# A change to a kernel

A Trainium2 kernel in raw Bass. Each change is traced through the code before it is run; then its result is given, and at the end why.

## The inputs

From the reference program:

~~~python
kernel_name = 'mk_prb_d2_jaxref_r8_7fa0b8'
~~~

The reference program's inputs, by name, type and shape:

~~~text
L0_attn_x: float32 [8, 512, 128]
L0_attn_Wk: float32 [128, 128]
L0_attn_Wq: float32 [128, 128]
L0_attn_Wv: float32 [128, 128]
L0_attn_Wo: float32 [128, 128]
L0_attn_bo: float32 [128]
L0_attn_kln_w: float32 [8]
L0_attn_kln_b: float32 [8]
L0_attn_qln_w: float32 [8]
L0_attn_qln_b: float32 [8]
L0_ffn_norm_gamma: float32 [128]
L0_ffn_slot_norm_gamma: float32 [128]
L0_ffn_slot_embeds: float32 [8, 64, 128]
L0_ffn_w1: float32 [8, 128, 512]
L0_ffn_b1: float32 [8, 512]
L0_ffn_w2: float32 [8, 512, 128]
L0_ffn_b2: float32 [8, 128]
L1_attn_w_q12: float32 [128, 256]
L1_attn_w_k12: float32 [128, 256]
L1_attn_w_v: float32 [128, 128]
L1_attn_lambda_q1: float32 [128]
L1_attn_lambda_k1: float32 [128]
L1_attn_lambda_q2: float32 [128]
L1_attn_lambda_k2: float32 [128]
L1_ffn_ln1_weight: float32 [128]
L1_ffn_ln1_bias: float32 [128]
L1_ffn_ln2_weight: float32 [128]
L1_ffn_ln2_bias: float32 [128]
L1_ffn_qkv_weight: float32 [256, 128]
L1_ffn_proj_weight: float32 [128, 128]
L1_ffn_router_weight: float32 [128, 8]
L1_ffn_moe_w1: float32 [8, 128, 512]
L1_ffn_moe_w2: float32 [8, 512, 128]
~~~

## The kernel

This version passes the check below. Parts that the changes do not touch are left out, as marked.

~~~python
from contextlib import ExitStack
import concourse.bass as bass
from concourse import mybir
ALU = mybir.AluOpType
ACT = mybir.ActivationFunctionType
F32 = mybir.dt.float32
F32R = mybir.dt.float32r
BF16 = mybir.dt.bfloat16
I32 = mybir.dt.int32
X = mybir.AxisListType.X
P = 128
B, T, D = 8, 512, 128
NT = T // P
TILES = B * NT
H, HD = 16, 8
ES, EXP, SLOTS = 512, 8, 64
HID = 512
NJ = HID // P
EPS = 1e-5
NEG = -1.0e30
BIG = 3.0e38
PT_AT = (0, T, 2 * T - P, 3 * T - 3 * P)
KV, S1 = 8, 8
NA = TILES // 2
A_TURN_BANKS = (0, 1, 6, 7)
RW = D + 1
CAP = 1280
class Chain:
    def __init__(self, eng, sem):
        self.eng, self.sem, self.start, self.n, self.it, self.per = eng, sem, 0, 0, 0, 0
    def loop(self, it, per):
        self.start, self.n, self.it, self.per = self.start + self.n, 0, it, per
    def end_loop(self, times):
        assert self.n == self.per, (self.n, self.per)
        self.start, self.n, self.it, self.per = self.start + times * self.per, 0, 0, 0
    def link(self, ins):
        self.n += 1
        ins.then_inc(self.sem, 1)
        self.eng.wait_ge(self.sem, self.it * self.per + (self.start + self.n))
def at(half, par, per, n):
    return half * (2 * per) + (par * per + n)
G = 4
NG = H // G
SL = 32
class Rounds:
    def __init__(self, times, ahead, period, length, streams):
        items, self.early, self.period = [], set(), period
        for time, item in times:
            if time < ahead:
                time += length
                self.early.add(item)
            items.append((time, item))
        self.order = [item for _, item in sorted(items)]
        self.streams = {name: [x for x in self.order if belongs(x)] for name, belongs in streams.items()}
    def passed(self, stream, it, ahead, kind, g, i):
        item = (kind, g % self.period, i)
        names = self.streams[stream]
        back = ahead + g // self.period - (item in self.early)
        return it * len(names) + ((2 + back) * len(names) + names.index(item) + 1)
    def place_before(self, stream, item, step, first):
        names = self.streams[stream]
        n = names.index(item)
        if first:
            earlier = [x for x in names[n % step:n:step] if x in self.early]
            return (earlier[-1], False) if earlier else (None, False)
        if n >= step:
            return names[n - step], False
        return names[-1 - (len(names) - 1 - n) % step], True
    def value(self, stream, it, item, earlier):
        names = self.streams[stream]
        return it * len(names) + ((1 if earlier else 2) * len(names) + names.index(item) + 1)
class Skip:
    def __init__(self, rounds, eng, sem, stream, times=1):
        self.eng, self.sem, self.names, self.times = eng, sem, rounds.streams[stream], times
        self.early = rounds.early
        self.past(-len(self.names))
    def past(self, given):
        n = given
        while n < len(self.names) and (n < 0 or self.names[n] not in self.early):
            n += 1
        if n > given:
            if given > 0:
                self.eng.wait_ge(self.sem, self.times * (len(self.names) + given))
            self.eng.sem_inc(self.sem, self.times * (n - given))
    def after(self, item):
        self.past(self.names.index(item) + 1)
AHEAD = 16.2
PG = 2 * NG
def item_times():
    for g in range(PG):
        for i in range(8):
            yield 8 * g + i, ("q", g, i)
            yield 8 * g + i + 12.3, ("k", g, i)
        for kt in range(NT):
            yield 8 * g + 2 * kt + 14.9, ("m", g, kt)
            yield 8 * g + 2 * kt + 16.3, ("pv", g, kt)
        yield 8 * g - 11.2, ("K", g, 0)
        yield 8 * g - 4.8, ("Q", g, 0)
        yield 8 * g + 9.6, ("Z", g, 0)
        yield 8 * g + 22.4 + 16.3 - 15.5, ("O", g, 0)
        if g % NG == NG - 1:
            yield 8 * g + 24.0, ("A", g, 0)
            yield 8 * g + 28.0, ("W", g, 0)
B_ROUNDS = Rounds(item_times(), AHEAD, PG, 8 * PG, {
    "q": lambda x: x[0] == "q", "k": lambda x: x[0] == "k", "unit": lambda x: x[0] in "qk",
    "m": lambda x: x[0] == "m", "pv": lambda x: x[0] == "pv", "ot": lambda x: x[0] == "pv" and x[2] == NT - 1,
    "rows": lambda x: x[0] == "q" and x[2] == 7, "misc": lambda x: x[0] in "KQZOAW",
    "K0": lambda x: x[0] == "K" and x[1] % NG == 0, "K1": lambda x: x[0] == "K" and x[1] % NG == 1,
    "K2": lambda x: x[0] == "K" and x[1] % NG == 2, "K3": lambda x: x[0] == "K" and x[1] % NG == 3})
EARLY = B_ROUNDS.early
def pair_of_banks(unit):
    return B_ROUNDS.streams["unit"].index(unit) % 3
def c_item_times():
    for b in range(2):
        t0 = 8 * b
        yield t0 - 4.0, ("g", b, 0)
        yield t0 - 2.3, ("x", b, 0)
        for u in range(8):
            yield t0 + u, ("l", b, u)
            if u >= 4:
                yield t0 + u + 1.8, ("c", b, u)
            yield t0 + u + (2.4 if u < 4 else 3.1), ("u", b, u)
        yield t0 + 11.4, ("s", b, 0)
C_ROUNDS = Rounds(c_item_times(), 3.45, 2, 16, {
# ... lines 125 to 127 left out
C_TURN_BANKS = (0, 1, 7)
LAMBDA_INIT = 0.8
DSCALE = float(D) ** -0.25
# ... lines 131 to 151 left out
D_ROUNDS = Rounds(d_item_times(), 4.1, 2, 16, {
    "y": lambda x: x[0] == "y", "misc": lambda x: x[0] in "YPV", "s": lambda x: x[0] == "s",
    "c": lambda x: x[0] == "c", "T": lambda x: x[0] == "T", "w": lambda x: x[0] == "w", "o": lambda x: x[0] == "o"})
def g_item_times():
    for e in range(2):
        for c, (turn, hidden, output) in enumerate(((-2.5, 0, 2), (-1.5, 1, 4), (-0.8, 3, 5))):
            yield 6 * e + turn, ("t", e, c)
            yield 6 * e + hidden, ("h", e, c)
            yield 6 * e + output, ("y", e, c)
G_ROUNDS = Rounds(g_item_times(), 0, 2, 12, {
    "t": lambda x: x[0] == "t", "h": lambda x: x[0] == "h", "y": lambda x: x[0] == "y"})
FQ = 4
SEEN = ((0, 3, 4, 7), (1, 2, 5, 6))
def build(nc, x_in, wqkv_in, wo_in, bo_in, qlnw_in, qlnb_in, klnw_in, klnb_in, gam_in, sgam_in, slots_in,
# ... lines 166 to 168 left out
    with ctx:
        def sb(name, shape, dt=F32, at=None):
            return (at or ctx).enter_context(nc.sbuf_tensor(name, shape, dt))
        def sem(name):
            return ctx.enter_context(nc.semaphore(name))
        pair01 = [ctx.enter_context(nc.psum_tensor(f"banks{i}", [P, 2, 512], F32)) for i in range(4)]
# ... lines 175 to 184 left out
        bo = sb("bo", [P, D])
        eps = sb("eps", [P, 1])
        turns = sem("turns")
# ... lines 188 to 195 left out
        qkv = sb("qkv", [P, TILES, 3 * D], at=memQ)
# ... lines 197 to 211 left out
        memB = ctx.enter_context(ExitStack())
        Bm = lambda name, shape, dt=F32: sb("B_" + name, shape, dt, at=memB)
        identb = Bm("identb", [P, P], BF16)
        mask_q, mask_k = Bm("mask_q", [P, P], BF16), Bm("mask_k", [P, P])
        lnw, lnb = Bm("lnw", [P, 2, D]), Bm("lnb", [P, 2, D])
        ln8 = Bm("ln8", [P, 4, HD])
        n1 = Bm("n1", [P, NT, D])
        qs, ks = Bm("qs", [P, 2, NT, H * SL], F32R), Bm("ks", [P, 2, NT, H * SL], F32R)
        vp = Bm("vp", [P, 2, NT, H * SL])
# ... lines 221 to 224 left out
        pt = Bm("pt", [P, G, NT * (NT + 1) // 2 * P])
# ... lines 226 to 230 left out
        B_ks, B_qs, B_v, B_bo = sem("B_k_split"), sem("B_q_split"), sem("B_v_padded"), sem("B_bo_added")
        B_mf, B_me = sem("B_misc_full"), sem("B_misc_empty")
        B_kp = [sem(f"B_kp{i}") for i in range(NG)]
        B_s1, B_mx, B_m = sem("B_scores_q"), sem("B_max"), sem("B_max_in_q")
        B_s2, B_ex = sem("B_scores_k"), sem("B_exp")
        B_md, B_pv, B_ot = sem("B_masked"), sem("B_pv"), sem("B_o_in_sbuf")
# ... lines 237 to 239 left out
        C = lambda name, shape, dt=F32: sb("C_" + name, shape, dt, at=memC)
# ... lines 241 to 275 left out
        C_st, C_op, C_os = [sem("C_staged_even"), sem("C_staged_odd")], sem("C_out_psum"), sem("C_out_sbuf")
        C_crs = sem("C_sums_inverted")
        memC.close()
        comb_dram = nc.dram_tensor("comb_dram", (B, P, 4 * T), F32, kind="Internal").ap()
# ... lines 280 to 354 left out
        CT = CAP // P
        CHUNKS = ((0, 4), (4, 4), (8, 2))
# ... lines 357 to 367 left out
        back = Fm("back", [P, 2, 2, NT, D])
# ... lines 369 to 372 left out
        rows_dram = nc.dram_tensor("rows_dram", (EXP * CAP, RW), F32, kind="Internal").ap()
        y_dram = nc.dram_tensor("y_dram", (2 * B * T, D), F32, kind="Internal").ap()
        block = ctx.enter_context(nc.Block())
        @block.sync
        def _(sp):
# ... lines 378 to 388 left out
            def expert_weights(pr, par):
                sp.dma_start(w1[:, par, :], w1_in[bass.ds(pr * (2 * P) + par * P, P), :]).then_inc(C_w[par], 16)
                sp.dma_start(w2[:, par, :, :], w2_in[bass.ds(pr * (2 * HID) + par * HID, HID), :].rearrange(
                    "(j p) d -> p j d", p=P)).then_inc(C_w[par], 16)
# ... lines 393 to 406 left out
            with sp.Fori(0, B // 2) as hb:
                for par in range(2):
                    sp.wait_ge(C_op, at(hb, par, NT, NT))
                    sp.dma_start(cst[:, par, :, :].rearrange("p m n -> p (m n)"),
                                 comb_dram[bass.ds(hb * 2 + par, 1)].squeeze(0)).then_inc(C_st[par], 16)
            sp.wait_ge(B_const, 1)
            def spread_keys(it, first):
                skips = [Skip(B_ROUNDS, sp, B_kp[g], f"K{g}", 64) for g in range(NG)] if first else None
                for item in B_ROUNDS.streams["misc"]:
                    kind, g, _ = item
                    if kind != "K" or (first and item not in EARLY):
                        continue
                    sp.wait_ge(B_me, B_ROUNDS.passed("misc", it, item in EARLY, kind, g, 0))
                    for r in range(G):
                        rows = slice(SL * r, SL * r + SL)
                        sp.dma_start(kp[rows, g % NG, r, :].bitcast(F32), kt_[rows, g % 2, :].bitcast(F32)
                                     ).then_inc(B_kp[g % NG], 16)
                    if first:
                        skips[g % NG].after(item)
            spread_keys(-1, True)
            with sp.Fori(0, B // 2) as it:
                spread_keys(it, False)
            for g in range(NG):
                sp.wait_ge(B_kp[g], 64 * 2 * (B // 2 + 2))
            sp.sem_inc(B_end, 1)
            sp.wait_ge(B_end, 5)
            sp.dma_start(lnc[:], lnc_in).then_inc(D_ln, 16)
# ... lines 434 to 449 left out
            def load_weights(pr, par):
                sp.dma_start(gw1[:, par, :], mw1_in[bass.ds(pr * (2 * P) + par * P, P), :]).then_inc(G_w[par], 16)
                sp.dma_start(gw2[:, par, :, :], mw2_in[bass.ds(pr * (2 * HID) + par * HID, HID), :].rearrange(
                    "(j p) d -> p j d", p=P)).then_inc(G_w[par], 16)
            def load_rows(pr, par):
                sp.dma_start(xe[:, par, :, :], rows_dram[bass.ds(pr * (2 * CAP) + par * CAP, CAP), :].rearrange(
                    "(p n) d -> p n d", p=P)).then_inc(G_x[par], 16)
# ... lines 457 to 485 left out
        def _(pool):
# ... lines 487 to 494 left out
                pool.wait_ge(C_cw[par], 16 * (B // 2) + 16)
            own.link(g.tensor_copy(identb[:], ident[:]))
            own.link(g.memset(mask_q[:], 0.0))
            own.link(g.memset(mask_k[:], 1.0))
            own.link(g.affine_select(out=mask_q[:], in_=mask_q[:], compare_op=ALU.is_ge, fill=NEG, base=0,
                                     pattern=[[-1, P]], channel_multiplier=1))
            own.link(g.affine_select(out=mask_k[:], in_=mask_k[:], compare_op=ALU.is_ge, fill=0.0, base=0,
                                     pattern=[[1, P]], channel_multiplier=-1))
            g.memset(qs[:].bitcast(F32), 0.0)
            own.link(g.memset(ks[:].bitcast(F32), 0.0))
            own.link(g.memset(vp[:], 0.0))
# ... lines 506 to 513 left out
                own.link(g.tensor_scalar(lnb[:, n].rearrange("p (h c) -> p h c", c=HD), ln8[:, 2 + n:3 + n, :].broadcast_to([P, H, HD]),
                                         float(HD) ** -0.5 if n == 0 else 1.0, 0.0, ALU.mult, ALU.add))
            pool.wait_ge(B_const, 1)
            with pool.Fori(0, B // 2) as hb:
                own.loop(hb, 2 * 8)
                for par in range(2):
                    i0 = hb * (2 * NT) + par * NT
                    g_last = NG * par + NG - 1 - PG
                    for n, padded, ready in ((1, ks, B_ks), (0, qs, B_qs)):
                        pool.wait_ge(B_mf, B_ROUNDS.passed("misc", hb, False, "KZ"[1 - n], g_last, 0))
                        pool.sem_inc(turns, 1)
                        src = qkv[:, bass.ds(i0, NT), n * D:(n + 1) * D].rearrange("p t (h c) -> p t h c", c=HD)
                        dst = padded[:, par].rearrange("p t (h s) -> p (t h) s", s=SL)
                        if n == 0:
                            g.memset(dst[:, :, 3 * HD:3 * HD + 2].bitcast(F32), 0.0)
                        own.link(g.tensor_tensor(n1[:].rearrange("p t (h c) -> p t h c", c=HD), src,
                                                 rst8[:, bass.ds(i0, NT), n * H:(n + 1) * H].unsqueeze(3)
                                                 .broadcast_to([P, NT, H, HD]), ALU.mult))
                        own.link(g.tensor_tensor(n1[:], n1[:], lnw[:, n].unsqueeze(1).broadcast_to([P, NT, D]), ALU.mult))
                        own.link(g.tensor_tensor(n1[:], n1[:], lnb[:, n].unsqueeze(1).broadcast_to([P, NT, D]), ALU.add))
                        flat = n1[:].rearrange("p t (h c) -> p (t h) c", c=HD)
                        high = dst[:, :, 0:2 * HD] if n == 0 else dst.rearrange("p h (a c) -> p h a c", c=HD)[:, :, 0:3:2]
                        if n == 0:
                            high = high.rearrange("p h (a c) -> p h a c", a=2)
                        pool.sem_inc(turns, 1)
                        own.link(g.tensor_copy(high, flat.unsqueeze(2).broadcast_to([P, NT * H, 2, HD])))
                        low = dst[:, :, 2 * HD:3 * HD] if n == 0 else dst[:, :, HD:2 * HD]
                        g.tensor_tensor(low, flat, dst[:, :, 0:HD].bitcast(F32), ALU.subtract).then_inc(ready, 1)
                        pool.wait_ge(ready, hb * 2 + (par + 1))
                    pool.wait_ge(B_pv, B_ROUNDS.passed("pv", hb, False, "pv", g_last, NT - 1))
                    pool.sem_inc(turns, 1)
                    for t in range(NT):
                        ins = g.tensor_copy(vp[:, par, t, :].rearrange("p (h s) -> p h s", s=SL)[:, :, 0:HD],
                                            qkv[:, bass.ds(i0 + t, 1), 2 * D:3 * D].squeeze(1)
                                            .rearrange("p (h c) -> p h c", c=HD))
                    ins.then_inc(B_v, 1)
                    xb = x[:, bass.ds(i0, NT), :]
                    pool.wait_ge(C_os, TILES + 4)
                    g.tensor_tensor(xb, xb, bo[:].unsqueeze(1).broadcast_to([P, NT, D]), ALU.add).then_inc(B_bo, 1)
            own.end_loop(B // 2)
            for ready in (B_ks, B_qs, B_v):
                pool.wait_ge(ready, B)
                pool.sem_inc(ready, 2)
            pool.sem_inc(B_end, 1)
            pool.wait_ge(B_end, 5)
            pool.wait_ge(D_sd, 1)
# ... lines 560 to 572 left out
                    def at4(n):
                        return at(j, par, 4, n)
# ... lines 575 to 645 left out
        def _(dve):
# ... lines 647 to 713 left out
                    def wait(sem_, stream, *what):
                        dve.wait_ge(sem_, C_ROUNDS.passed(stream, it, ahead, *what))
# ... lines 716 to 761 left out
            with dve.Fori(0, B // 2) as hb:
                for par in range(2):
                    for t in range(NT):
                        i = hb * (2 * NT) + (par * NT + t)
                        xi = x[:, bass.ds(i, 1), :].squeeze(1)
                        dve.wait_ge(C_op, at(hb, par, NT, t + 1) + 2 * NT)
                        v.scalar_tensor_tensor(out=xi, in0=bank[t][:, 0:D], scalar=crs[:, bass.ds(i, 1)], in1=xi,
                                               op0=ALU.mult, op1=ALU.add).then_inc(C_os, 1)
            def dve_round(it, first):
                skips = {"q": Skip(B_ROUNDS, dve, B_mx, "q"), "m": Skip(B_ROUNDS, dve, B_md, "m"), "rows": Skip(B_ROUNDS, dve, B_m, "rows")} if first else None
                def max_q(item):
                    _, g, i = item
                    qt, hp = divmod(i, 2)
                    dve.wait_ge(B_s1, B_ROUNDS.passed("q", it, item in EARLY, "q", g, i))
                    v.tensor_reduce(mneg[:, g % 2, qt, 2 * hp:2 * hp + 2], banks2[pair_of_banks(item)][:, :, 0:(qt + 1) * P],
                                    X, ALU.max, negate=True).then_inc(B_mx, 1)
                def max_rows(item):
                    _, g, i = item
                    dve.wait_ge(B_mx, B_ROUNDS.passed("q", it, item in EARLY, "q", g, i))
                    rows = qs[:, g // NG, :, :].rearrange("p t (h s) -> p t h s", s=SL)[:, :, G * (g % NG):G * (g % NG) + G, :]
                    own.link(v.tensor_copy(rows[:, :, :, 3 * HD], mneg[:, g % 2, :, :]))
                    v.tensor_tensor(rows[:, :, :, 3 * HD + 1], mneg[:, g % 2, :, :],
                                    rows[:, :, :, 3 * HD].bitcast(F32), ALU.subtract).then_inc(B_m, 1)
                def masked(item):
                    _, g, kt = item
                    dve.wait_ge(B_ex, B_ROUNDS.passed("k", it, item in EARLY, "k", g, 2 * kt + 1))
                    w = pt[:, :, PT_AT[kt]:PT_AT[kt] + P]
                    v.scalar_tensor_tensor(out=w, in0=w, scalar=BIG, in1=mask_k[:].unsqueeze(1).broadcast_to([P, G, P]),
                                           op0=ALU.min, op1=ALU.mult).then_inc(B_md, 1)
                def normalise(g):
                    dve.wait_ge(B_mf, B_ROUNDS.passed("misc", it, False, "O", g, 0))
                    o = bank[6][:].rearrange("p (t h s) -> p t h s", t=NT, h=G)
                    own.link(v.reciprocal(orc[:], o[:, :, :, HD]))
                    if g % NG == 0:
                        dve.wait_ge(B_mf, B_ROUNDS.passed("misc", it, False, "A", g - 1, 0))
                    c0 = (g % NG) * G * HD
                    own.link(v.tensor_tensor(
                        atok[:, :, c0:c0 + G * HD].rearrange("p t (h c) -> p t h c", c=HD),
                        o[:, :, :, 0:HD], orc[:].unsqueeze(3).broadcast_to([P, NT, G, HD]), ALU.mult))
                    dve.sem_inc(B_me, 1)
                def residual(g):
                    dve.wait_ge(B_mf, B_ROUNDS.passed("misc", it, False, "W", g, 0))
                    dve.wait_ge(B_bo, at(it, g // NG, 1, 1))
                    xb = x[:, bass.ds(it * (2 * NT) + (g // NG) * NT, NT), :].rearrange("p t d -> p (t d)")
                    own.link(v.tensor_tensor(xb, bank[6][:], xb, ALU.add))
                    dve.sem_inc(B_me, 1)
                    i0 = it * (2 * NT) + (g // NG) * NT
                    for t in range(NT):
                        ins = v.bn_stats(bn6[:, t, :], x[:, bass.ds(i0 + t, 1), :].squeeze(1))
                    own.link(ins)
                    dve.sem_inc(turns, 1)
                    for t in range(NT):
                        ins = v.bn_aggr(mv[:, t, :], bn6[:, t, :])
                    own.link(ins)
                    own.link(v.tensor_copy(st[:, bass.ds(i0, NT), :], mv[:]))
                for item in B_ROUNDS.order:
                    kind, g, i = item
                    if first and item not in EARLY:
                        continue
                    if kind == "q":
                        max_q(item)
# ... lines 823 to 825 left out
                            max_rows(item)
                            if first:
                                skips["rows"].after(item)
                    elif kind == "m":
                        masked(item)
                        if first:
                            skips["m"].after(item)
                    elif kind == "O":
                        normalise(g)
                    elif kind == "W":
                        residual(g)
            dve_round(-1, True)
            with dve.Fori(0, B // 2) as it:
                own.loop(it, PG * 3 + 2 * 4)
                dve_round(it, False)
            own.end_loop(B // 2)
            dve.sem_inc(B_end, 1)
            v.tensor_copy(sd[:], st[:, 0:TILES, 1]).then_inc(D_var, 1)
            dve.wait_ge(D_sd, 1)
# ... lines 845 to 881 left out
                    def wait(sem_, stream, *what):
                        dve.wait_ge(sem_, D_ROUNDS.passed(stream, it, item in D_ROUNDS.early, *what))
# ... lines 884 to 987 left out
                    def wide(small):
                        return small.unsqueeze(2).broadcast_to([P, 2 * NT, EXP])
                    def best(src, top, one_hot):
                        own.link(v.tensor_reduce(top, src, X, ALU.max))
                        own.link(v.tensor_tensor(ra[:, h], src, wide(top), ALU.is_equal))
                        own.link(v.tensor_tensor(ra[:, h], ra[:, h], desc[:].unsqueeze(1).broadcast_to([P, 2 * NT, EXP]),
                                                 ALU.mult))
                        own.link(v.tensor_reduce(r3[:, h], ra[:, h], X, ALU.max))
                        own.link(v.tensor_tensor(one_hot, ra[:, h], wide(r3[:, h]), ALU.is_equal))
# ... lines 997 to 1089 left out
        def _(act):
# ... lines 1091 to 1126 left out
                    def wait(sem_, stream, *what):
                        act.wait_ge(sem_, C_ROUNDS.passed(stream, it, ahead, *what))
# ... lines 1129 to 1164 left out
            act.wait_ge(C_ps, 8 + 2)
            for n, w in enumerate((qlnw_in, klnw_in, qlnb_in, klnb_in)):
                act.dma_start(ln8[:, n, :], w.partition_broadcast(P)).then_inc(B_in, 16)
            def act_round(it, first):
                skips = {n: Skip(B_ROUNDS, act, s_, n) for n, s_ in (("k", B_ex), ("ot", B_ot), ("misc", B_me))} if first else None
                def turned(item, dst):
                    kind, g, _ = item
                    act.wait_ge(B_mf, B_ROUNDS.passed("misc", it, item in EARLY, kind, g, 0))
                    if kind == "K":
                        act.wait_ge(B_kp[(g - 2) % NG], 64 * B_ROUNDS.passed(f"K{(g - 2) % NG}", it, item in EARLY, "K", g - 2, 0))
                    a.copy(dst, bank[6][:]).then_inc(B_me, 1)
                def expo(item):
                    _, g, i = item
                    kt, hp = divmod(i, 2)
                    act.wait_ge(B_s2, B_ROUNDS.passed("k", it, item in EARLY, "k", g, i))
                    act.wait_ge(B_pv, B_ROUNDS.passed("pv", it, item in EARLY, "pv", g - 1, kt))
                    w = T - kt * P
                    a.activation(pt[:, 2 * hp:2 * hp + 2, PT_AT[kt]:PT_AT[kt] + w], banks2[pair_of_banks(item)][:, :, 0:w],
                                 ACT.Exp).then_inc(B_ex, 1)
                def out_T(item):
                    _, g, kt = item
                    act.wait_ge(B_pv, B_ROUNDS.passed("pv", it, item in EARLY, "pv", g, kt))
                    a.copy(ot[:, g % 2, :], bank[7][:]).then_inc(B_ot, 1)
                for item in B_ROUNDS.order:
                    kind, g, i = item
                    if first and item not in EARLY:
                        continue
                    if kind == "k":
                        expo(item)
                        if first:
                            skips["k"].after(item)
                    elif kind == "pv" and i == NT - 1:
                        out_T(item)
                        if first:
                            skips["ot"].after(item)
                    elif kind in ("K", "Q", "Z", "A"):
                        turned(item, {"K": kt_[:, g % 2, :], "Q": qt1[:, g % 2, :], "Z": qt2[:, g % 2, :], "A": aT[:]}[kind])
                        if first:
                            skips["misc"].after(item)
            act.wait_ge(C_os, TILES + 4)
            act_round(-1, True)
            with act.Fori(0, B // 2) as it:
                act_round(it, False)
            act.sem_inc(B_end, 1)
            act.wait_ge(B_end, 5)
            act.wait_ge(D_var, 1)
            a.activation(sd[:], sd[:], ACT.Sqrt, bias=eps[:, 0:1]).then_inc(D_sd, 1)
# ... lines 1212 to 1235 left out
                    def wait(sem_, stream, *what):
                        act.wait_ge(sem_, D_ROUNDS.passed(stream, it, item in D_ROUNDS.early, *what))
# ... lines 1238 to 1314 left out
        def _(pe):
# ... lines 1316 to 1347 left out
                    def wait(sem_, stream, *what):
                        pe.wait_ge(sem_, C_ROUNDS.passed(stream, it, ahead, *what))
# ... lines 1350 to 1425 left out
                                            eo[:, bass.ds(hb * 2 + par, 1), m, :].squeeze(1), start=(m == 0),
                                            stop=(m == 3))
                        ins.then_inc(C_op, 1)
            def pe_round(it, first):
                def batches(item):
                    return it * 2 + (2 * (item in EARLY) + item[1] // NG + 1)
                def free_banks(item):
                    before, earlier = B_ROUNDS.place_before("unit", item, 3, first)
                    if before:
                        pe.wait_ge(B_mx if before[0] == "q" else B_ex,
                                   B_ROUNDS.value(before[0], it, before, earlier))
                    return pair_of_banks(item)
                def scores_q(item):
                    _, g, i = item
                    qt, hp = divmod(i, 2)
                    ring = free_banks(item)
                    if i == 0:
                        pe.wait_ge(B_me, B_ROUNDS.passed("misc", it, item in EARLY, "Q", g, 0))
                        pe.wait_ge(B_kp[g % NG], 64 * B_ROUNDS.passed(f"K{g % NG}", it, item in EARLY, "K", g, 0))
                    for h in range(2):
                        dst = banks2[ring][:, h, 0:(qt + 1) * P]
                        t_.matmul(dst, qt1[:, g % 2, qt * P:(qt + 1) * P], kp[:, g % NG, 2 * hp + h, 0:(qt + 1) * P],
                                  start=True, stop=False)
                        ins = t_.matmul(banks2[ring][:, h, qt * P:(qt + 1) * P], identb[:], mask_q[:],
                                        start=False, stop=True)
                    ins.then_inc(B_s1, 1)
                def scores_k(item):
                    _, g, i = item
                    kt, hp = divmod(i, 2)
                    ring = free_banks(item)
                    if i == 0:
                        pe.wait_ge(B_me, B_ROUNDS.passed("misc", it, item in EARLY, "Z", g, 0))
                    for h in range(2):
                        dst = banks2[ring][:, h, 0:T - kt * P]
                        ins = t_.matmul(dst, kp[:, g % NG, 2 * hp + h, kt * P:(kt + 1) * P], qt2[:, g % 2, kt * P:T],
                                        start=True, stop=True)
                    ins.then_inc(B_s2, 1)
                def weigh_values(item):
# ... lines 1464 to 1469 left out
                    for r in range(G):
                        h = G * (g % NG) + r
                        ins = t_.matmul(bank[7][SL * r:SL * r + SL, kt * P:T],
                                        vp[:, g // NG, kt, SL * h:SL * h + SL],
                                        pt[:, r, PT_AT[kt]:PT_AT[kt] + T - kt * P], start=(kt == 0), stop=(kt == NT - 1))
                    ins.then_inc(B_pv, 1)
                def through_bank_6(item):
                    kind, g, _ = item
                    before, earlier = B_ROUNDS.place_before("misc", item, 1, first)
                    if before:
                        pe.wait_ge(B_me, B_ROUNDS.value("misc", it, before, earlier))
                    c0 = (g % NG) * P
                    if kind == "K":
                        if g % NG == 0:
                            pe.wait_ge(B_ks, batches(item))
                        blocks = [ks[:, g // NG, t, c0:c0 + P].bitcast(F32) for t in range(NT)]
                    elif kind in "QZ":
                        if kind == "Z":
                            pe.wait_ge(B_m, B_ROUNDS.passed("rows", it, item in EARLY, "q", g, 7))
                        elif g % NG == 0:
                            pe.wait_ge(B_qs, batches(item))
                        blocks = [qs[:, g // NG, t, c0:c0 + P].bitcast(F32) for t in range(NT)]
                    elif kind == "O":
                        pe.wait_ge(B_ot, B_ROUNDS.passed("ot", it, item in EARLY, "pv", g, NT - 1))
                        blocks = [ot[:, g % 2, t * P:(t + 1) * P] for t in range(NT)]
                    elif kind == "A":
                        blocks = [atok[:, t, :] for t in range(NT)]
                    for t in range(NT):
                        dst = bank[6][:, t * P:(t + 1) * P]
                        if kind == "W":
                            ins = t_.matmul(dst, aT[:, t * P:(t + 1) * P], wo[:], start=True, stop=True)
                        else:
                            ins = t_.transpose(dst, blocks[t], ident[:])
                    ins.then_inc(B_mf, 1)
                for item in B_ROUNDS.order:
                    kind, g, i = item
                    if first and item not in EARLY:
                        continue
                    if kind == "m":
                        continue
                    if kind == "q":
                        scores_q(item)
# ... lines 1512 to 1518 left out
                        skips["misc" if kind in "KQZOAW" else kind].after(item)
            pe.wait_ge(B_const, 1)
            pe_round(-1, True)
            with pe.Fori(0, B // 2) as it:
                pe_round(it, False)
            pe.sem_inc(B_end, 1)
            pe.wait_ge(D_ln, 16 * 2)
            pe.sem_inc(D_lt, 2)
            pe.sem_inc(D_gq, 4)
# ... lines 1528 to 1550 left out
                    def wait(sem_, stream, *what):
                        pe.wait_ge(sem_, D_ROUNDS.passed(stream, it, item in D_ROUNDS.early, *what))
# ... lines 1553 to 1716 left out
def kernel(**inputs):
    import numpy as np
    import concourse.bacc as bacc
    from concourse.bass_utils import run_bass_kernel_spmd
    nc = bacc.Bacc("TRN2", target_bir_lowering=False, num_devices=1)
    arrays = {k: np.ascontiguousarray(v) for k, v in host_args(inputs).items()}
    args = {k: nc.dram_tensor(k, v.shape, mybir.dt.from_np(v.dtype), kind="ExternalInput").ap()
            for k, v in arrays.items()}
    out = nc.dram_tensor("out", (B * T, D), F32, kind="ExternalOutput").ap()
    build(nc, *args.values(), out)
    r = run_bass_kernel_spmd(nc, [arrays], core_ids=[0])
    return r.results[0]["out"].reshape(B, T, D)
~~~

## The check

Each version is built for the chip and then run in the instruction-level simulator with its race detector on. The run must end, and the outputs must be finite and agree with the reference within bounds. A version can fail by a data race, a semaphore race, a deadlock, NaN or inf, wrong values, a read of memory that it has not written, or a refusal by the build. The simulator fills memory that was never written with NaN and refuses most reads of bytes that still belong to an earlier tile.

## Change 1, to the kernel above

~~~diff
--- before.py
+++ after.py
@@ -18,7 +18,6 @@
 NJ = HID // P
 EPS = 1e-5
 NEG = -1.0e30
-BIG = 3.0e38
 PT_AT = (0, T, 2 * T - P, 3 * T - 3 * P)
 KV, S1 = 8, 8
 NA = TILES // 2
@@ -84,7 +83,7 @@
             self.eng.sem_inc(self.sem, self.times * (n - given))
     def after(self, item):
         self.past(self.names.index(item) + 1)
-AHEAD = 16.2
+AHEAD = 16.5
 PG = 2 * NG
 def item_times():
     for g in range(PG):
@@ -93,14 +92,20 @@
             yield 8 * g + i + 12.3, ("k", g, i)
         for kt in range(NT):
             yield 8 * g + 2 * kt + 14.9, ("m", g, kt)
-            yield 8 * g + 2 * kt + 16.3, ("pv", g, kt)
+            yield 8 * g + 2 * kt + 16.9, ("pv", g, kt)
         yield 8 * g - 11.2, ("K", g, 0)
         yield 8 * g - 4.8, ("Q", g, 0)
         yield 8 * g + 9.6, ("Z", g, 0)
-        yield 8 * g + 22.4 + 16.3 - 15.5, ("O", g, 0)
+        yield 8 * g + 23.9, ("O", g, 0)
         if g % NG == NG - 1:
-            yield 8 * g + 24.0, ("A", g, 0)
+            yield 8 * g + 25.0, ("A", g, 0)
             yield 8 * g + 28.0, ("W", g, 0)
+    for b in range(PG // NG):
+        for n in range(5):
+            yield 8 * NG * b - 29.3 + 1.6 * n, ("nk", b, n)
+            yield 8 * NG * b - 21.3 + 1.6 * n, ("nq", b, n)
+        yield 8 * NG * b - 13.1, ("nv", b, 0)
+        yield 8 * NG * b - 11.1, ("nb", b, 0)
 B_ROUNDS = Rounds(item_times(), AHEAD, PG, 8 * PG, {
     "q": lambda x: x[0] == "q", "k": lambda x: x[0] == "k", "unit": lambda x: x[0] in "qk",
     "m": lambda x: x[0] == "m", "pv": lambda x: x[0] == "pv", "ot": lambda x: x[0] == "pv" and x[2] == NT - 1,
@@ -212,7 +217,7 @@
         memB = ctx.enter_context(ExitStack())
         Bm = lambda name, shape, dt=F32: sb("B_" + name, shape, dt, at=memB)
         identb = Bm("identb", [P, P], BF16)
-        mask_q, mask_k = Bm("mask_q", [P, P], BF16), Bm("mask_k", [P, P])
+        mask_q = Bm("mask_q", [P, P], BF16)
         lnw, lnb = Bm("lnw", [P, 2, D]), Bm("lnb", [P, 2, D])
         ln8 = Bm("ln8", [P, 4, HD])
         n1 = Bm("n1", [P, NT, D])
@@ -410,11 +415,11 @@
                     sp.dma_start(cst[:, par, :, :].rearrange("p m n -> p (m n)"),
                                  comb_dram[bass.ds(hb * 2 + par, 1)].squeeze(0)).then_inc(C_st[par], 16)
             sp.wait_ge(B_const, 1)
-            def spread_keys(it, first):
+            def spread_keys(it, first, last=False):
                 skips = [Skip(B_ROUNDS, sp, B_kp[g], f"K{g}", 64) for g in range(NG)] if first else None
                 for item in B_ROUNDS.streams["misc"]:
                     kind, g, _ = item
-                    if kind != "K" or (first and item not in EARLY):
+                    if kind != "K" or (first and item not in EARLY) or (last and item in EARLY):
                         continue
                     sp.wait_ge(B_me, B_ROUNDS.passed("misc", it, item in EARLY, kind, g, 0))
                     for r in range(G):
@@ -424,10 +429,11 @@
                     if first:
                         skips[g % NG].after(item)
             spread_keys(-1, True)
-            with sp.Fori(0, B // 2) as it:
+            with sp.Fori(0, B // 2 - 1) as it:
                 spread_keys(it, False)
+            spread_keys(B // 2 - 1, False, True)
             for g in range(NG):
-                sp.wait_ge(B_kp[g], 64 * 2 * (B // 2 + 2))
+                sp.wait_ge(B_kp[g], 64 * (2 * (B // 2 + 2) - 1))
             sp.sem_inc(B_end, 1)
             sp.wait_ge(B_end, 5)
             sp.dma_start(lnc[:], lnc_in).then_inc(D_ln, 16)
@@ -495,11 +501,8 @@
                 pool.wait_ge(C_cw[par], 16 * (B // 2) + 16)
             own.link(g.tensor_copy(identb[:], ident[:]))
             own.link(g.memset(mask_q[:], 0.0))
-            own.link(g.memset(mask_k[:], 1.0))
             own.link(g.affine_select(out=mask_q[:], in_=mask_q[:], compare_op=ALU.is_ge, fill=NEG, base=0,
                                      pattern=[[-1, P]], channel_multiplier=1))
-            own.link(g.affine_select(out=mask_k[:], in_=mask_k[:], compare_op=ALU.is_ge, fill=0.0, base=0,
-                                     pattern=[[1, P]], channel_multiplier=-1))
             g.memset(qs[:].bitcast(F32), 0.0)
             own.link(g.memset(ks[:].bitcast(F32), 0.0))
             own.link(g.memset(vp[:], 0.0))
@@ -514,46 +517,75 @@
                 own.link(g.tensor_scalar(lnb[:, n].rearrange("p (h c) -> p h c", c=HD), ln8[:, 2 + n:3 + n, :].broadcast_to([P, H, HD]),
                                          float(HD) ** -0.5 if n == 0 else 1.0, 0.0, ALU.mult, ALU.add))
             pool.wait_ge(B_const, 1)
-            with pool.Fori(0, B // 2) as hb:
-                own.loop(hb, 2 * 8)
-                for par in range(2):
-                    i0 = hb * (2 * NT) + par * NT
-                    g_last = NG * par + NG - 1 - PG
-                    for n, padded, ready in ((1, ks, B_ks), (0, qs, B_qs)):
-                        pool.wait_ge(B_mf, B_ROUNDS.passed("misc", hb, False, "KZ"[1 - n], g_last, 0))
+            pool.wait_ge(C_os, TILES + 4)
+            def pool_round(it, first, last=False):
+                skips = Skip(B_ROUNDS, pool, B_md, "m") if first else None
+                def masked(item):
+                    _, g_, kt = item
+                    pool.wait_ge(B_ex, B_ROUNDS.passed("k", it, item in EARLY, "k", g_, 2 * kt + 1))
+                    pool.sem_inc(turns, 1)
+                    w = pt[:, :, PT_AT[kt]:PT_AT[kt] + P]
+                    g.affine_select(out=w, in_=w, compare_op=ALU.is_ge, fill=0.0, base=0, pattern=[[0, G], [1, P]],
+                                    channel_multiplier=-1).then_inc(B_md, 1)
+                def normed(item, n, padded, ready):
+                    _, b, step = item
+                    ahead = item in EARLY
+                    i0 = (it + ahead) * (2 * NT) + b * NT
+                    dst = padded[:, b].rearrange("p t (h s) -> p (t h) s", s=SL)
+                    if step == 0:
+                        pool.wait_ge(B_mf, B_ROUNDS.passed("misc", it, ahead, "KZ"[1 - n], NG * b + NG - 1 - PG, 0))
                         pool.sem_inc(turns, 1)
-                        src = qkv[:, bass.ds(i0, NT), n * D:(n + 1) * D].rearrange("p t (h c) -> p t h c", c=HD)
-                        dst = padded[:, par].rearrange("p t (h s) -> p (t h) s", s=SL)
                         if n == 0:
                             g.memset(dst[:, :, 3 * HD:3 * HD + 2].bitcast(F32), 0.0)
+                        src = qkv[:, bass.ds(i0, NT), n * D:(n + 1) * D].rearrange("p t (h c) -> p t h c", c=HD)
                         own.link(g.tensor_tensor(n1[:].rearrange("p t (h c) -> p t h c", c=HD), src,
                                                  rst8[:, bass.ds(i0, NT), n * H:(n + 1) * H].unsqueeze(3)
                                                  .broadcast_to([P, NT, H, HD]), ALU.mult))
-                        own.link(g.tensor_tensor(n1[:], n1[:], lnw[:, n].unsqueeze(1).broadcast_to([P, NT, D]), ALU.mult))
-                        own.link(g.tensor_tensor(n1[:], n1[:], lnb[:, n].unsqueeze(1).broadcast_to([P, NT, D]), ALU.add))
+                    elif step < 3:
+                        own.link(g.tensor_tensor(n1[:], n1[:], (lnw, lnb)[step - 1][:, n].unsqueeze(1)
+                                                 .broadcast_to([P, NT, D]), (ALU.mult, ALU.add)[step - 1]))
+                    else:
                         flat = n1[:].rearrange("p t (h c) -> p (t h) c", c=HD)
-                        high = dst[:, :, 0:2 * HD] if n == 0 else dst.rearrange("p h (a c) -> p h a c", c=HD)[:, :, 0:3:2]
-                        if n == 0:
-                            high = high.rearrange("p h (a c) -> p h a c", a=2)
+                        if step == 3:
+                            high = dst[:, :, 0:2 * HD] if n == 0 else dst.rearrange("p h (a c) -> p h a c", c=HD)[:, :, 0:3:2]
+                            if n == 0:
+                                high = high.rearrange("p h (a c) -> p h a c", a=2)
+                            own.link(g.tensor_copy(high, flat.unsqueeze(2).broadcast_to([P, NT * H, 2, HD])))
+                        else:
+                            low = dst[:, :, 2 * HD:3 * HD] if n == 0 else dst[:, :, HD:2 * HD]
+                            g.tensor_tensor(low, flat, dst[:, :, 0:HD].bitcast(F32), ALU.subtract).then_inc(ready, 1)
+                            pool.wait_ge(ready, it * 2 + (2 * ahead + b + 1))
+                for item in B_ROUNDS.order:
+                    kind, b, n = item
+                    ahead = item in EARLY
+                    if kind not in ("m", "nk", "nq", "nv", "nb") or (first and not ahead) or (last and ahead):
+                        continue
+                    if kind == "m":
+                        masked(item)
+                        if first:
+                            skips.after(item)
+                    elif kind == "nk":
+                        normed(item, 1, ks, B_ks)
+                    elif kind == "nq":
+                        normed(item, 0, qs, B_qs)
+                    elif kind == "nv":
+                        pool.wait_ge(B_pv, B_ROUNDS.passed("pv", it, ahead, "pv", NG * b + NG - 1 - PG, NT - 1))
                         pool.sem_inc(turns, 1)
-                        own.link(g.tensor_copy(high, flat.unsqueeze(2).broadcast_to([P, NT * H, 2, HD])))
-                        low = dst[:, :, 2 * HD:3 * HD] if n == 0 else dst[:, :, HD:2 * HD]
-                        g.tensor_tensor(low, flat, dst[:, :, 0:HD].bitcast(F32), ALU.subtract).then_inc(ready, 1)
-                        pool.wait_ge(ready, hb * 2 + (par + 1))
-                    pool.wait_ge(B_pv, B_ROUNDS.passed("pv", hb, False, "pv", g_last, NT - 1))
-                    pool.sem_inc(turns, 1)
-                    for t in range(NT):
-                        ins = g.tensor_copy(vp[:, par, t, :].rearrange("p (h s) -> p h s", s=SL)[:, :, 0:HD],
-                                            qkv[:, bass.ds(i0 + t, 1), 2 * D:3 * D].squeeze(1)
-                                            .rearrange("p (h c) -> p h c", c=HD))
-                    ins.then_inc(B_v, 1)
-                    xb = x[:, bass.ds(i0, NT), :]
-                    pool.wait_ge(C_os, TILES + 4)
-                    g.tensor_tensor(xb, xb, bo[:].unsqueeze(1).broadcast_to([P, NT, D]), ALU.add).then_inc(B_bo, 1)
-            own.end_loop(B // 2)
-            for ready in (B_ks, B_qs, B_v):
-                pool.wait_ge(ready, B)
-                pool.sem_inc(ready, 2)
+                        i0 = (it + ahead) * (2 * NT) + b * NT
+                        for t in range(NT):
+                            ins = g.tensor_copy(vp[:, b, t, :].rearrange("p (h s) -> p h s", s=SL)[:, :, 0:HD],
+                                                qkv[:, bass.ds(i0 + t, 1), 2 * D:3 * D].squeeze(1)
+                                                .rearrange("p (h c) -> p h c", c=HD))
+                        ins.then_inc(B_v, 1)
+                    else:
+                        xb = x[:, bass.ds((it + ahead) * (2 * NT) + b * NT, NT), :]
+                        g.tensor_tensor(xb, xb, bo[:].unsqueeze(1).broadcast_to([P, NT, D]), ALU.add).then_inc(B_bo, 1)
+            pool_round(-1, True)
+            with pool.Fori(0, B // 2 - 1) as it:
+                own.loop(it, 2 * 2 * 4)
+                pool_round(it, False)
+            own.end_loop(B // 2 - 1)
+            pool_round(B // 2 - 1, False, True)
             pool.sem_inc(B_end, 1)
             pool.wait_ge(B_end, 5)
             pool.wait_ge(D_sd, 1)
@@ -767,8 +799,8 @@
                         dve.wait_ge(C_op, at(hb, par, NT, t + 1) + 2 * NT)
                         v.scalar_tensor_tensor(out=xi, in0=bank[t][:, 0:D], scalar=crs[:, bass.ds(i, 1)], in1=xi,
                                                op0=ALU.mult, op1=ALU.add).then_inc(C_os, 1)
-            def dve_round(it, first):
-                skips = {"q": Skip(B_ROUNDS, dve, B_mx, "q"), "m": Skip(B_ROUNDS, dve, B_md, "m"), "rows": Skip(B_ROUNDS, dve, B_m, "rows")} if first else None
+            def dve_round(it, first, last=False):
+                skips = {"q": Skip(B_ROUNDS, dve, B_mx, "q"), "rows": Skip(B_ROUNDS, dve, B_m, "rows")} if first else None
                 def max_q(item):
                     _, g, i = item
                     qt, hp = divmod(i, 2)
@@ -782,12 +814,6 @@
                     own.link(v.tensor_copy(rows[:, :, :, 3 * HD], mneg[:, g % 2, :, :]))
                     v.tensor_tensor(rows[:, :, :, 3 * HD + 1], mneg[:, g % 2, :, :],
                                     rows[:, :, :, 3 * HD].bitcast(F32), ALU.subtract).then_inc(B_m, 1)
-                def masked(item):
-                    _, g, kt = item
-                    dve.wait_ge(B_ex, B_ROUNDS.passed("k", it, item in EARLY, "k", g, 2 * kt + 1))
-                    w = pt[:, :, PT_AT[kt]:PT_AT[kt] + P]
-                    v.scalar_tensor_tensor(out=w, in0=w, scalar=BIG, in1=mask_k[:].unsqueeze(1).broadcast_to([P, G, P]),
-                                           op0=ALU.min, op1=ALU.mult).then_inc(B_md, 1)
                 def normalise(g):
                     dve.wait_ge(B_mf, B_ROUNDS.passed("misc", it, False, "O", g, 0))
                     o = bank[6][:].rearrange("p (t h s) -> p t h s", t=NT, h=G)
@@ -816,7 +842,7 @@
                     own.link(v.tensor_copy(st[:, bass.ds(i0, NT), :], mv[:]))
                 for item in B_ROUNDS.order:
                     kind, g, i = item
-                    if first and item not in EARLY:
+                    if (first and item not in EARLY) or (last and item in EARLY):
                         continue
                     if kind == "q":
                         max_q(item)
@@ -826,19 +852,16 @@
                             max_rows(item)
                             if first:
                                 skips["rows"].after(item)
-                    elif kind == "m":
-                        masked(item)
-                        if first:
-                            skips["m"].after(item)
                     elif kind == "O":
                         normalise(g)
                     elif kind == "W":
                         residual(g)
             dve_round(-1, True)
-            with dve.Fori(0, B // 2) as it:
+            with dve.Fori(0, B // 2 - 1) as it:
                 own.loop(it, PG * 3 + 2 * 4)
                 dve_round(it, False)
-            own.end_loop(B // 2)
+            own.end_loop(B // 2 - 1)
+            dve_round(B // 2 - 1, False, True)
             dve.sem_inc(B_end, 1)
             v.tensor_copy(sd[:], st[:, 0:TILES, 1]).then_inc(D_var, 1)
             dve.wait_ge(D_sd, 1)
@@ -1165,7 +1188,7 @@
             act.wait_ge(C_ps, 8 + 2)
             for n, w in enumerate((qlnw_in, klnw_in, qlnb_in, klnb_in)):
                 act.dma_start(ln8[:, n, :], w.partition_broadcast(P)).then_inc(B_in, 16)
-            def act_round(it, first):
+            def act_round(it, first, last=False):
                 skips = {n: Skip(B_ROUNDS, act, s_, n) for n, s_ in (("k", B_ex), ("ot", B_ot), ("misc", B_me))} if first else None
                 def turned(item, dst):
                     kind, g, _ = item
@@ -1187,7 +1210,7 @@
                     a.copy(ot[:, g % 2, :], bank[7][:]).then_inc(B_ot, 1)
                 for item in B_ROUNDS.order:
                     kind, g, i = item
-                    if first and item not in EARLY:
+                    if (first and item not in EARLY) or (last and item in EARLY):
                         continue
                     if kind == "k":
                         expo(item)
@@ -1203,8 +1226,9 @@
                             skips["misc"].after(item)
             act.wait_ge(C_os, TILES + 4)
             act_round(-1, True)
-            with act.Fori(0, B // 2) as it:
+            with act.Fori(0, B // 2 - 1) as it:
                 act_round(it, False)
+            act_round(B // 2 - 1, False, True)
             act.sem_inc(B_end, 1)
             act.wait_ge(B_end, 5)
             act.wait_ge(D_var, 1)
@@ -1426,7 +1450,7 @@
                                             eo[:, bass.ds(hb * 2 + par, 1), m, :].squeeze(1), start=(m == 0),
                                             stop=(m == 3))
                         ins.then_inc(C_op, 1)
-            def pe_round(it, first):
+            def pe_round(it, first, last=False):
                 def batches(item):
                     return it * 2 + (2 * (item in EARLY) + item[1] // NG + 1)
                 def free_banks(item):
@@ -1503,9 +1527,9 @@
                     ins.then_inc(B_mf, 1)
                 for item in B_ROUNDS.order:
                     kind, g, i = item
-                    if first and item not in EARLY:
+                    if (first and item not in EARLY) or (last and item in EARLY):
                         continue
-                    if kind == "m":
+                    if kind in ("m", "nk", "nq", "nv", "nb"):
                         continue
                     if kind == "q":
                         scores_q(item)
@@ -1519,8 +1543,9 @@
                         skips["misc" if kind in "KQZOAW" else kind].after(item)
             pe.wait_ge(B_const, 1)
             pe_round(-1, True)
-            with pe.Fori(0, B // 2) as it:
+            with pe.Fori(0, B // 2 - 1) as it:
                 pe_round(it, False)
+            pe_round(B // 2 - 1, False, True)
             pe.sem_inc(B_end, 1)
             pe.wait_ge(D_ln, 16 * 2)
             pe.sem_inc(D_lt, 2)
~~~

### Trace

1. Hunks in order.
- `BIG` is dropped. `AHEAD` goes 16.2 to 16.5. The times of `pv`, `O` and `A` move. New items `nk`, `nq`, `nv`, `nb` are added.
- `mask_k` goes from the allocation and from the Pool setup.
- SP `spread_keys`: new `last`, loop of 3 trips plus a final call, final wait on `B_kp` reduced by one item.
- Pool: the old batch loop becomes `pool_round`, with `masked` by `affine_select` on `pt`, and `normed`, values, bias as scheduled items. The closing `sem_inc(ready, 2)` goes.
- DVE: `masked` goes; `last`; 3 trips plus a last round.
- ACT and PE: the same `last` filter, 3 trips plus a last round.

2. New kinds and stream predicates. Does `x[0] in "KQZOAW"` or `in "qk"` catch `"nk"` or `"nq"`? Substring tests: `"nk"` is in neither string, nor is `"nq"`, `"nv"` or `"nb"`. Streams keep their members.

3. Early set, times below 16.5: q of g 0 and 1, `q2` i 0; k0 i 0 to 4 (16.3 now enters); m0 kt 0; K0 to K3, Q0 to Q2, Z0. Batch 0 of the new items is all early; batch 1 has nk (2.7 to 9.1) and nq steps 0 to 3 (10.7 to 15.5) early, while nq step 4 (17.1), nv and nb are not. Is `n1` overwritten between nq steps 3 and 4 of batch 1? Step 3 sits at 79.5, step 4 at 17.1 of the next round, and the next writer of `n1` is nk of batch 0 at 34.7. Closed.

4. `masked` on Pool. Operand `pt` is SBUF, legal for Pool. The predicate is j - p >= 0, fill 0, replacing the 1/0 mask of the same sense; an infinite exp above the diagonal is replaced rather than multiplied, so `BIG` has no remaining reader. Pool waits on `B_ex` for `2 * kt + 1`, and increments `B_md` on the instruction itself. The PE wait on `B_md` is in `weigh_values`, which is left out.

5. Pool chain: nk gives 4 links, nq 4, two batches: 16 = `2 * 2 * 4`. `end_loop(B // 2 - 1)` advances 48. In the last round links continue from there. `ready` waits: round -1, nk b0 waits -2 + 2 + 0 + 1 = 1, b1 waits 2; nq b1 step 4 in trip 0 waits 2; consistent with PE's `batches`.

6. Reuse waits in Pool. nk b0 waits on K3 with back 1 - 1 - 1 = -1; at it = -1 the value is idx + 1, met by the initial skip. nq b1 step 0 (74.7) waits on Z7 (65.6, same round), nv b0 (50.9) on pv3 kt 3 (46.9), nv b1 (18.9) on pv7 of the previous round. `nb` writes its own batch of `x` after one earlier `C_os` wait; `residual` waits `B_bo`. These close.

7. DVE chain: 8 rows + 16 in `normalise` + 8 in `residual` = 32 = `PG * 3 + 2 * 4`. SP: K0's stream holds 2 items; after round -1 the count is 4, three trips give 10, the last gives 11 = 2 * 6 - 1. Closed.

8. The last round skips early items, whose increments then never come. Does any remaining item wait for one of them? The PE line is `before, earlier = B_ROUNDS.place_before("misc", item, 1, first)` and then `pe.wait_ge(B_me, B_ROUNDS.value("misc", it, before, earlier))`. `place_before` with `first` false returns `names[n - step], False` whether or not that name is early, and receives no `last`.

9. The misc stream by hand: Z1 17.6, Q3 19.2, K4 20.8, O0 23.9, Z2 25.6, Q4 27.2, K5 28.8, O1 31.9, Z3 33.6, Q5 35.2, K6 36.8, O2 39.9, Z4 41.6, Q6 43.2, K7 44.8, O3 47.9, A3 49.0, Z5 49.6, Q7 51.2, W3 52.0, K0 52.8 (early, index 20), O4 55.9 (index 21). The length is 8 * 4 + 4 = 36. So O4's predecessor is K0.

10. The counter `B_me`. Round -1 leaves it at 2 * 36 = 72, counting skips. Three trips add 108: 180. In trip 0, K0 is executed, so O4 waits for 2 * 36 + 21 = 93 and gets it; a middle trip likewise. In the last call it = 3: O4 waits for 3 * 36 + 2 * 36 + 20 + 1 = 201. The increments before O4 are the 20 non-early items at indices 0 to 19: 200.

11. Can anything else bring the 201st? `turned` for K0 on ACT is excluded by `(last and item in EARLY)`. PE does not transpose K0 either. The next ACT misc item is Z6 (57.6), which waits on `B_mf` from a PE instruction after O4 in PE's program order. DVE's O4 waits on `B_mf` from O4 itself. SP and Pool only wait on `B_me` or do not touch it; a `Skip` on `B_me` exists only when `first`. Lines 1512 to 1518 of PE are left out, but they carry no changed line and follow the filter, and `through_bank_6` is printed whole. PE stops at O4 in the last round.

12. The same pattern in banks 0 to 5: `free_banks` for k6 i 5 (65.3) has predecessors q0_1 (65), k6_4 (64.3), q0_0 (64). Its third-back item is q0_0, early. q's stream has 64 items, q0_0 at index 47. It would want `B_mx` at 5 * 64 + 48 = 368, while DVE stops at 320 + 47 = 367. A second stall, later than O4.

13. Did the earlier version have this? Its loop ran all `B // 2` trips with the early items included, so K0 and q0_0 were also executed in the final trip and every count was met. Removing those items removed their increments, but not the waits that count them. Pool's `sem_inc(ready, 2)`, by contrast, was rightly no longer needed, as PE has no early batch to wait for.

14. Consequence: PE never reaches `pe.sem_inc(B_end, 1)`; DVE waits for `B_mf` of O4, ACT for Z6, and the others at `B_end` >= 5.

15. Weighing. The rescheduled Pool work closes on the printed lines, with `B_md`'s reader unseen. The missing `B_me` increment of K0 is certain on every schedule, in the last round, short by exactly one (200 against 201); the `B_mx` shortage stands behind it. The forecast is a hang with PE waiting at O4 of the final round.

Verdict before the run: it deadlocks (chance of passing: 4 in 100).

### Result

The version deadlocked.

~~~text
DeadlockException: Deadlock detected!
simulate(): machine quiescent with 6 timeline(s) still parked — deadlock:
  Core 0: ACT waits for PE, PE waits for ACT.
  The program has branches, so an instruction said to be still to come may never run.
  Core 0: ACT is stuck at I-6846 (EventSemaphore, just before kernel.py:1205): B_scores_k (Sem139) is 359 and must be >= 360. PE I-10150 (Matmult, kernel.py:1484) would add 1, but comes 11 instructions after I-10136, where PE is stuck; 19 more instructions would add to it.
  Core 0: PE is stuck at I-10136 (EventSemaphore, just before kernel.py:1526): B_misc_empty (Sem131) is 200 and must be >= 201. ACT I-6852 (TensorCopy, kernel.py:1198) would add 1, but comes 4 instructions after I-6846, where ACT is stuck; 7 more instructions would add to it.
  Core 0: PL is stuck at I-1048 (EventSemaphore, just before kernel.py:528): B_exp (Sem140) is 359 and must be >= 361. ACT I-6847 (Activation, kernel.py:1205) would add 1, but comes 1 instruction after I-6846, where ACT is stuck; 19 more instructions would add to it.
  Core 0: SP is stuck at I-286 (DMACopy, kernel.py:439): B_over (Sem144) is 1 and must be >= 5. PL I-1077 (EventSemaphore, just before kernel.py:592) would add 1, but comes 20 instructions after I-1048, where PL is stuck; 3 more instructions would add to it.
  Core 0: DVE is stuck at I-3520 (Reciprocal, kernel.py:820): B_misc_full (Sem130) is 200 and must be >= 202. PE I-10140 (Matmult, kernel.py:1526) would add 1, but comes 4 instructions after I-10136, where PE is stuck; 7 more instructions would add to it.
~~~

## Trying a fix

Steps 8 to 12 found it: `B_misc_empty` stays at 200 under PE's 201. DVE's 202 on `B_misc_full` lacks K0's increment too. ACT and PE must supply the skipped misc counts, and `free_banks` must pass over skipped units to the bank's last real user.

~~~diff
--- before.py
+++ after.py
@@ -57,5 +57,5 @@
         back = ahead + g // self.period - (item in self.early)
         return it * len(names) + ((2 + back) * len(names) + names.index(item) + 1)
-    def place_before(self, stream, item, step, first):
+    def place_before(self, stream, item, step, first, last=False):
         names = self.streams[stream]
         n = names.index(item)
@@ -64,5 +64,8 @@
             return (earlier[-1], False) if earlier else (None, False)
         if n >= step:
-            return names[n - step], False
+            n -= step
+            while last and names[n] in self.early:
+                n -= step
+            return names[n], False
         return names[-1 - (len(names) - 1 - n) % step], True
     def value(self, stream, it, item, earlier):
@@ -1211,4 +1214,7 @@
                 for item in B_ROUNDS.order:
                     kind, g, i = item
+                    if last and item in EARLY and kind in "KQZ":
+                        act.wait_ge(B_me, B_ROUNDS.value("misc", it, item, False) - 1)
+                        act.sem_inc(B_me, 1)
                     if (first and item not in EARLY) or (last and item in EARLY):
                         continue
@@ -1455,5 +1461,5 @@
                     return it * 2 + (2 * (item in EARLY) + item[1] // NG + 1)
                 def free_banks(item):
-                    before, earlier = B_ROUNDS.place_before("unit", item, 3, first)
+                    before, earlier = B_ROUNDS.place_before("unit", item, 3, first, last)
                     if before:
                         pe.wait_ge(B_mx if before[0] == "q" else B_ex,
@@ -1528,4 +1534,7 @@
                 for item in B_ROUNDS.order:
                     kind, g, i = item
+                    if last and item in EARLY and kind in "KQZ":
+                        pe.wait_ge(B_mf, B_ROUNDS.value("misc", it, item, False) - 1)
+                        pe.sem_inc(B_mf, 1)
                     if (first and item not in EARLY) or (last and item in EARLY):
                         continue
~~~

K0 brings `B_me` and `B_mf` to 201, and later misc counts line up; each added increment first waits for all before it. The skipped items of `q`, `k`, `m` and `rows` end their streams, so only the bank walk needs care: k6 i 5 now waits for k6 i 2. ACT waiting for DVE's W3 repeats the normal round's order. The remaining risk is a left-out reader, or a race or wrong value that the hang hid. Chance of passing: 84 in 100.

The patched version passed the check.

The run confirms that the supplied counts and the bank walk together end the hang, with no race reported; no run tested a hunk alone, and the patched version was not run on a chip. The patch cures the fault and keeps the whole change. It adds some order in the last round: ACT and PE stop at each skipped `K`, `Q` or `Z` item until the earlier counts have come. The printed lines show no other place to mend.

## Why change 1 failed

The rule comes from the code: `passed` and `value` count places in the full stream, so each place up to and including the awaited one must still bring its increment, or the wait must leave it out. Before the change every trip of the `B // 2` loop ran the early items too, which kept places and counts equal.

A chip would hang too. The Trainium skill lists unsatisfiable semaphore waits as a cause of kernel hangs.

The trace in hindsight. The forecast of a deadlock was right. Steps 8 to 11 decided it.

Step 14 is false in "ACT for Z6": ACT stops earlier, at the `B_s2` wait for k5 i 4. It is also false in "the others at `B_end` >= 5": only SP is there, while Pool waits for `B_ex`. Step 5's "In the last round links continue from there" is false: there `pool_round` keeps nq step 4, nv and nb of batch 1 plus masks, none with `own.link`.

Step 11's "DVE's O4 waits on `B_mf` from O4 itself" is incomplete in a way that matters: DVE needs 202, one more than O4 alone would bring. Step 12's `B_mx` shortage recounts, but no run showed it as a stall; the patched version walks past the skipped units. Steps 4 and 6 lean on left-out PE lines.

To carry over. When a final round of a software pipeline is peeled and skips the prefetched items, recheck every absolute semaphore wait in that round, both the reuse waits on a predecessor and the position counts: either count only the items that still run, or supply the skipped increments in order.
